# A change to a kernel

A Trainium2 kernel in raw Bass. Each change is traced through the code before it is run; then its result is given, and at the end why.

## The inputs

The reference program's inputs, by name, type and shape:

~~~text
x: float32 [16, 128, 256]
ctx_1024: float32 [16, 128, 256]
mask_1x1xSxS2_if1: int32 [1, 1, 128, 128]
mask_BxSxS2_fk0: float32 [16, 128, 128]
g_xattn: float32 [2]
g_ffn: float32 [2]
L0_xattn_Wq: float32 [256, 256]
L0_xattn_bq: float32 [256]
L0_xattn_Wk: float32 [256, 256]
L0_xattn_bk: float32 [256]
L0_xattn_Wv: float32 [256, 256]
L0_xattn_bv: float32 [256]
L0_xattn_Wo: float32 [256, 256]
L0_xattn_bo: float32 [256]
L0_ffn_Wg: float32 [8, 256, 256]
L0_ffn_Wu: float32 [8, 256, 256]
L0_ffn_Wd: float32 [8, 256, 256]
L0_ffn_Wr: float32 [256, 8]
L0_ffn_temperature: float32 [1]
L1_xattn_Wq: float32 [256, 256]
L1_xattn_bq: float32 [256]
L1_xattn_Wk: float32 [256, 256]
L1_xattn_bk: float32 [256]
L1_xattn_Wv: float32 [256, 256]
L1_xattn_bv: float32 [256]
L1_ffn_wg: float32 [256, 8]
L1_ffn_w1: float32 [8, 256, 1024]
L1_ffn_w2: float32 [8, 1024, 256]
~~~

## The kernel

This version passes the check below. Parts that the changes do not touch are left out, as marked.

~~~python
import math
from contextlib import ExitStack
import numpy as np
import concourse.bass as bass
from concourse import mybir
ALU = mybir.AluOpType
ACT = mybir.ActivationFunctionType
AX = mybir.AxisListType
F32 = mybir.dt.float32
F32R = mybir.dt.float32r
BF16 = mybir.dt.bfloat16
I32 = mybir.dt.int32
P = 128
B, S, D = 16, 128, 256
K2 = D // P
H, DH = 16, 16
T = B * S
GB = 4
G = B // GB
GT = GB * S
UNITS = 2 * B
# ... lines 22 to 26 left out
NH = B // 2
STEPS = B + 5
F1 = 1024
CAP = T // E
# ... lines 31 to 56 left out
        self.sem, self.per = sem, per
    def credit(self, eng):
        eng.sem_inc(self.sem, self.per)
    def now(self, g, n):
        return g * self.per + (self.per + n)
# ... lines 62 to 65 left out
class Steps(Signal):
    def __init__(self, sem, per):
        super().__init__(sem, per)
        self.last = 0
    def done(self, ins):
        ins.then_inc(self.sem, 1)
        self.last += 1
        return self.last
def block_kernel(nc, x, ctxT, maskf, mask0, gx, gf, wa0, bcols, bv0, bo0, w0, wrs, temp, wa1, bv1,
                 w1, w2, const, out, slots, kept):
    with ExitStack() as ctx:
        def sem(name):
            return ctx.enter_context(nc.semaphore(name))
        def sb(name, cols, dt=F32):
            return ctx.enter_context(nc.sbuf_tensor(name, [P, cols], dt))
        psum = ctx.enter_context(nc.psum_tensor("psum", [P, 8, 512], F32))
        ps = psum
        MX, ST, TL, GA, UP, DN = 0, 2, 4, 5, 6, 7
        x_all = sb("x_all", B * ROW).rearrange("p (t c) -> p t c", c=ROW)
# ... lines 85 to 136 left out
        w4 = [[w.rearrange("p (a n) -> p a n", a=2) for w in pair(2 * 2048)] for _ in range(2)]
        diT = [[w.rearrange("p (k c) -> p k c", k=K2) for w in pair(K2 * CAP)] for _ in range(2)]
        h4 = [[w.rearrange("p (f c) -> p f c", f=8) for w in pair(8 * CAP)] for _ in range(2)]
# ... lines 140 to 194 left out
        tok_idx = sb("tok_idx", B, I32)
# ... lines 196 to 199 left out
        raw4 = [fcut(4096).rearrange("p (a n) -> p a n", a=2) for _ in range(2)]
        xd = [fcut(D) for _ in range(2)]
        yo = [[fcut(D) for j in range(2)] for i in range(2)]
# ... lines 203 to 213 left out
        def alone(eng):
            eng.sem_inc(s_passed, 1)
# ... lines 216 to 254 left out
        s_disp = sem("rows_dispatched")
        c3_hi, c3_lo = signal("ctx3_high", 1), signal("ctx3_low", 1)
        na, nat = signal("xn2_ready", GB), signal("xn2_transposed", GB)
        na_hi, na_lo = signal("xn2T_high", 2), signal("xn2T_low", 2)
        nb, nbt = signal("xn3_ready", GB), signal("xn3_transposed", GB)
        nb_hi, nb_lo = signal("xn3T_high", 2), signal("xn3T_low", 2)
        pk3, pv3, pq3 = signal("k1_projected", 2), signal("v1_projected", 2), signal("q1_projected", 2)
        k1_ok, v1_ok, q1_ok = signal("k1_ready", 2), signal("v1_ready", 2), signal("q1_ready", 2)
        s1 = signal("scores1_ready", 1)
        s1m, m1 = signal("scores1_masked", 1), signal("max1_ready", 1)
        e1 = signal("probs1_ready", GB)
        t1 = signal("probs1_transposed", 1)
        p1_ok = signal("probs1T_ready", 1)
        a1 = signal("attn1_ready", 2)
        x3 = signal("x3_ready", GB)
        l1, l1c, l1t = signal("logits1_ready", 1), signal("logits1_copied", 1), signal("logits1_transposed", 1)
        ex1, r1e = signal("gate_shift_ready", 1), signal("gate_exp_ready", 1)
        oh1, loc1 = signal("onehot_ready", 1), signal("places_ready", 1)
# ... lines 273 to 279 stand in the diff
        xd_t = signal("slots_transposed", 2)
        di_hi, di_lo = signal("slotsT_high", 2), signal("slotsT_low", 2)
        h1, h1_hi, h1_lo = signal("hidden_ready", 16), signal("hidden_high", 16), signal("hidden_low", 16)
        d4 = signal("expert1_out_ready", 2)
        y4 = signal("rows_out_ready", 2)
# ... lines 285 to 290 stand in the diff
            return t[:, :, 2 * c * P:(2 * c + 2) * P].rearrange("p k (b t) -> p b k t", b=2)
        def slot_cols(t):
            return t.rearrange("p k (b t) -> p b k t", b=2)
        def in_bank(i):
            return ps[:, i, :].rearrange("p (b k t) -> p b k t", b=2, k=K2)
        def halves(i):
            return ps[:, i, :].rearrange("p (m t) -> p m t", m=2)
        def front(i):
            return ps[:, i, 0:2 * P].rearrange("p (k t) -> p k t", k=K2)
        def x1_bank(b):
            return DN if b < GB - 1 else TL
        def experts_of(b):
            return 2 * (b - GB) - 1, 2 * (b - GB)
        def routed_at(b):
            return b // GB - 1 if b % GB == 0 and 0 < b // GB <= G else None
        def norm_at(b):
# ... lines 307 to 316 left out
        def _(sp):
# ... lines 318 to 338 left out
            for i, b in enumerate((bv0, bo0, bv1)):
# ... lines 340 to 347 left out
            x_load(2, 4, B)
# ... lines 349 to 367 left out
            def ctx_load(g):
                sp.wait_ge(c3_lo.sem, c3_lo.before(g, 1))
                alone(sp)
                sp.wait_ge(c3_hi.sem, c3_hi.before(g, 1))
                alone(sp)
                sp.dma_start(c_in, ctxT[:, bass.ds(g * GT, GT)].rearrange("(k p) t -> p k t", p=P)).then_inc(s_c3, 16)
            def mask_load(g):
                sp.wait_ge(s1m.sem, s1m.before(g, 1))
                alone(sp)
                sp.dma_start(mask, maskf[bass.ds(g * GB, GB)].rearrange("b q k -> q b k")).then_inc(s_m3, 16)
            def base_out(g):
                sp.wait_ge(x3.sem, x3.now(g, GB))
                alone(sp)
                sp.dma_start(out[bass.ds(g * GB, GB)].rearrange("b s d -> s b d"), x_all[:, bass.ds(g * GB, GB), 0:D]
                             ).then_inc(s_base, 16)
            def load4(i, e):
                sp.dma_start(raw4[i][:, 0, :].rearrange("p (k n) -> p k n", k=K2),
                             w1[e].rearrange("e (k p) n -> p (e k) n", p=P)).then_inc(s_raw4[i], 16)
                sp.dma_start(raw4[i][:, 1, :].rearrange("p (f n) -> p f n", f=8),
                             w2[e].rearrange("e (f p) n -> p (e f) n", p=P)).then_inc(s_raw4[i], 16)
            for b in range(STEPS):
                h = (b + 1) // 2 + 1
                if b == STEPS - 3:
                    sp.wait_ge(pv, B)
# ... lines 392 to 398 left out
                    if 0 <= n < E:
                        keep(n)
                    if E <= n + 2 < NF:
                        gate_up_load(n + 2)
                    if E <= n + 1 < NF:
                        down_load(n + 1)
            sp.wait_ge(hl, 2 * NF)
            mask_load(0)
            with sp.Fori(0, G - 1) as g:
                ctx_load(g + 1)
                mask_load(g + 1)
                base_out(g)
            sp.wait_ge(c3_lo.sem, c3_lo.total(G))
            sp.wait_ge(s1m.sem, s1m.total(G))
            load4(0, slice(0, 1))
            base_out(G - 1)
# ... lines 415 to 424 stand in the diff
                    sp.wait_ge(w4_hi.sem, w4_hi.now(g, 2 * i + 2))
                    alone(sp)
                    sp.wait_ge(w4_l1.sem, w4_l1.now(g, i + 1))
                    alone(sp)
                    sp.wait_ge(w4_l2.sem, w4_l2.now(g, i + 1))
                    alone(sp)
                    load4(i, bass.ds(2 * g + 2 + i, 1))
        @block.scalar
        def _(act):
            for s in (c3_hi,):
                s.credit(act)
            def ctx_high(h):
                act.wait_ge(s_c[h % 2], 16 * (h // 2) + 16)
                if h >= 2:
                    act.wait_ge(pj_k, 2 * (h - 2) + 2)
                    act.wait_ge(pj_v, h - 1)
                act.activation(cH[h % 2][0], c_half[h % 2], ACT.Copy).then_inc(c_hi, 1)
            def xn_high(h, bank):
# ... lines 443 to 445 left out
                act.activation(slot_cols(xH[h % 2][0]), in_bank(bank), ACT.Copy).then_inc(xt_hi, 1)
            def k_high(h, bank):
                act.wait_ge(pj_k, 2 * h + 2)
                for m in range(2):
# ... lines 450 to 452 left out
                    act.activation(kT[h % 2][0][:, m, :], halves(bank)[:, m, :], ACT.Identity, bias=biasc[:, 2 + m:3 + m]
                                   ).then_inc(k_hi, 1)
            def q_high(h, bank):
                act.wait_ge(pj_q, 2 * h + 2)
                for m in range(2):
                    if h >= 2:
                        act.wait_ge(sc_q, 4 * (h - 1))
                    act.activation(qT[h % 2][:, m, :], halves(bank)[:, m, :], ACT.Identity, bias=biasc[:, m:m + 1]
# ... lines 461 to 553 left out
            for b in range(GB, STEPS):
# ... lines 555 to 559 left out
                if b <= B:
# ... lines 561 to 563 left out
                if b < B:
# ... lines 565 to 569 left out
                if b <= B:
# ... lines 571 to 578 left out
                if b < B:
# ... lines 580 to 584 left out
                if b <= B and group is None:
# ... lines 586 to 599 left out
                if runs(fb):
                    h_high(fb, 1)
                if group is not None:
                    sigmoid_exp(group)
            for s in (w4_hi, na_hi, nb_hi, k1_ok, q1_ok, e1, p1_ok, l1c, r1e):
                s.credit(act)
            def split(g, i, a):
                act.wait_ge(s_raw4[i], 32 * g + 32)
                if not isinstance(g, int) or (g, i) != (0, 0):
                    act.wait_ge(d4.sem, d4.before(g, i + 1))
                act.activation(w4[i][0][:, a, :], raw4[i][:, a, :], ACT.Copy).then_inc(w4_hi.sem, 1)
            def turn3(ga, gb, gn):
                if gb is not None:
                    act.wait_ge(t1.sem, t1.now(gb, 1))
                    act.wait_ge(a1.sem, a1.before(gb, 2))
                    act.activation(p1T, ps[:, 4, :].rearrange("p (b q) -> p b q", b=GB), ACT.Copy).then_inc(p1_ok.sem, 1)
# ... lines 616 to 621 stand in the diff
                        act.wait_ge(pq3.sem, pq3.before(ga, 2))
                        act.activation(two_seqs(xnT[0], c), in_bank(2 + c), ACT.Copy).then_inc(na_hi.sem, 1)
                    for m in range(2):
                        act.wait_ge(pk3.sem, pk3.now(ga, m + 1))
                        act.wait_ge(s1.sem, s1.before(ga, 1))
                        act.activation(k1[:, m, :], ps[:, m, :], ACT.Identity, bias=biasc[:, 6 + m:7 + m]).then_inc(k1_ok.sem, 1)
                    for m in range(2):
                        act.wait_ge(pq3.sem, pq3.now(ga, m + 1))
                        act.activation(q1[:, m, :], ps[:, m, :], ACT.Identity, bias=bq1s[:, m:m + 1], scale=1.0 / 16
                                       ).then_inc(q1_ok.sem, 1)
                if gb is not None:
                    for c in range(2):
                        act.wait_ge(nbt.sem, nbt.now(gb, 2 * c + 2))
                        act.wait_ge(l1.sem, l1.before(gb, 1))
                        act.activation(two_seqs(xnT_b[0], c), in_bank(6 + c), ACT.Copy).then_inc(nb_hi.sem, 1)
                if gn is not None:
# ... lines 638 to 642 left out
                if ga is not None:
                    act.wait_ge(m1.sem, m1.now(ga, 1))
                    act.wait_ge(x3.sem, x3.before(ga, GB))
# ... lines 646 to 660 left out
                act.wait_ge(h1.sem, h1.before(g, 8 * i + 8))
                act.activation(slot_cols(diT[i][0]), in_bank(6 + i), ACT.Copy).then_inc(di_hi.sem, 1)
            def hidden(g, i, f):
                if f == 0:
                    act.wait_ge(d4.sem, d4.before(g, i + 1))
                act.wait_ge(h1.sem, h1.now(g, 8 * i + f + 1))
                act.activation(h4[i][0][:, f, :], ps[:, f % 4, 0:CAP], ACT.Relu).then_inc(h1_hi.sem, 1)
            def turn(g, last):
                for i in range(2):
                    nxt = (g, 1) if i == 0 else (g + 1, 0)
                    more = i == 0 or not last
                    for f in range(8):
                        hidden(g, i, f)
                        if more and f == 1:
                            split(*nxt, 0)
# ... lines 676 to 682 stand in the diff
            turn(E // 2 - 1, True)
        @block.vector
        def _(dve):
            su = s_setup
            for s in (na, dsa):
                s.credit(dve)
            def step(ins):
                dve.wait_ge(vs.sem, vs.done(ins))
            def weights_low(n):
                m = ORDER0[n]
                dve.wait_ge(s_wa_hi, n + 1)
                dve.tensor_tensor(wa[1][:, m, :, :], wa0_raw[:, m, :, :], wa[0][:, m, :, :], ALU.subtract).then_inc(s_wa_lo, 1)
            def constants_ready():
                dve.wait_ge(s_const, 16)
                su.done(dve.tensor_copy(parity[:, 1:2], cst[:, C_ODD:C_ODD + 1]))
                su.done(dve.tensor_scalar(parity[:, 0:1], cst[:, C_ODD:C_ODD + 1], -1.0, 1.0, ALU.mult, ALU.add))
                su.done(dve.tensor_scalar(neg_ident[:, :], ident, -1.0, None, ALU.mult))
                su.done(dve.tensor_copy(ident_b[:, :], ident))
            def masks_ready():
                dve.wait_ge(s_mask0, 16)
                su.done(dve.tensor_scalar(hide, mask0_raw, 0.0, HIDDEN, ALU.is_equal, ALU.mult))
                su.done(dve.tensor_scalar(ones_r[:, :], ident, 0.0, 1.0, ALU.mult, ALU.add))
                su.done(dve.memset(ones_b[:, :], 1.0))
                su.done(dve.tensor_copy(tri_b[:, :], cst[:, C_TRI:C_TRI + P]))
            def values_ready():
                for p in range(2):
                    su.done(dve.memset(v0[p][:, :, :, DH + 1:32], 0.0))
                    su.done(dve.memset(v0[p][:, :, :, DH:DH + 1], 1.0))
# ... lines 711 to 713 left out
            def fill_ready():
                su.done(dve.memset(fill[:, 0:ROW - 1], 0.0))
                dve.memset(fill[:, ROW - 1:ROW], float(2 * T)).then_inc(s_fill, 1)
            def small_ready():
                for i in range(2):
                    su.done(dve.memset(wr[i].bitcast(F32), 0.0))
                dve.wait_ge(su.sem, su.last)
                su.done(dve.tensor_copy(wr[0][:, :, :, 0:E], wr_raw))
                su.done(dve.memset(ones_before[:, :], 0.0))
                su.done(dve.tensor_copy(tokn[:, :], cst[:, C_TOK:C_TOK + 2 * GB]))
                su.done(dve.tensor_scalar(bq1s[:, :], biasc[:, 4:6], 1.0 / 16, None, ALU.mult))
                su.done(dve.reciprocal(scal[:, 5:6], scal[:, 4:5]))
                dve.wait_ge(su.sem, su.last)
                dve.tensor_tensor(wr[1][:, :, :, 0:E], wr_raw, wr[0][:, :, :, 0:E], ALU.subtract).then_inc(s_wr, 1)
# ... lines 728 to 732 left out
            def normalise(b, n, dst, done):
                dve.tensor_scalar(dst, x_all[:, b, 0:D], mv[:, n, 0:1], rstd[:, n:n + 1], ALU.subtract, ALU.mult
                                  ).then_inc(done, 1)
            def moments0(h):
                dve.wait_ge(s_x[min(h, 2)], 16)
                for i in range(2):
                    vs.done(dve.bn_stats(stats[:, i, :], x_all[:, 2 * h + i, 0:D]))
                dve.wait_ge(vs.sem, vs.last)
                for i in range(2):
                    vs.done(dve.bn_aggr(mv[:, i, :], stats[:, i, :]))
                dve.wait_ge(vs.sem, vs.last)
# ... lines 744 to 754 left out
            def xn_low(h, bank):
                dve.wait_ge(xt_hi, h + 1)
                dve.tensor_tensor(slot_cols(xH[h % 2][1]), in_bank(bank), slot_cols(xH[h % 2][0]), ALU.subtract).then_inc(xt_lo, 1)
            def k_low(h, bank):
                dve.wait_ge(k_hi, 2 * h + 2)
                for m in range(2):
                    dve.scalar_tensor_tensor(kT[h % 2][1][:, m, :], halves(bank)[:, m, :], biasc[:, 2 + m:3 + m],
                                             kT[h % 2][0][:, m, :], ALU.add, ALU.subtract).then_inc(k_lo, 1)
            def v_add(h, bank):
                dve.wait_ge(pj_v, h + 1)
                dve.tensor_tensor(v0[h % 2][:, :, :, 0:DH], ps[:, bank, :].rearrange("p (b h d) -> p b h d", b=2, d=DH),
                                  bv0r.rearrange("p (o h d) -> p o h d", o=1, d=DH).to_broadcast([P, 2, H, DH]), ALU.add
                                  ).then_inc(v_ok, 1)
            def q_low(h, bank):
                dve.wait_ge(q_hi, 2 * h + 2)
                for m in range(2):
                    if h:
                        dve.wait_ge(q_m, 4 * (h - 1) + 2 * m + 2)
                    dve.scalar_tensor_tensor(qL[:, m, :], halves(bank)[:, m, :], biasc[:, m:m + 1], qT[h % 2][:, m, :],
                                             ALU.add, ALU.subtract).then_inc(q_lo, 1)
# ... lines 775 to 794 left out
            def o_low(b):
                dve.wait_ge(oT_hi, b + 1)
                dve.tensor_tensor(oT[1], front(TL), oT[0], ALU.subtract).then_inc(oT_lo, 1)
# ... lines 798 to 820 left out
            def x1_low(b):
                dve.wait_ge(x1_hi, b + 1)
                sel = slice(b % GB * P, (b % GB + 1) * P)
                dve.tensor_tensor(xnF[b // GB % 2][1][:, :, sel], front(x1_bank(b)), xnF[b // GB % 2][0][:, :, sel],
                                  ALU.subtract).then_inc(x1_lo, 1)
# ... lines 826 to 830 left out
            def h_low(n, m):
                i = 2 * n + m
                dve.wait_ge(hh, i + 1)
                dve.tensor_tensor(hT[n % 2][1][:, m, :], gu[i % 2], hT[n % 2][0][:, m, :], ALU.subtract).then_inc(hl, 1)
            def accumulate(n, half):
# ... lines 836 to 841 left out
                for j in range(2):
                    t = 2 * half + j
                    ins = dve.scalar_tensor_tensor(x_all[:, g * GB + t, 0:D], ps[:, DN, j * D:(j + 1) * D],
                                                   w_exp[g % 2][:, t, e:e + 1], x_all[:, g * GB + t, 0:D], ALU.mult, ALU.add)
                    if j:
                        ins.then_inc(ac, 1)
                    else:
                        vs.done(ins)
# ... lines 850 to 853 left out
            def seq(ins):
                dve.wait_ge(re_step.sem, re_step.done(ins))
# ... lines 856 to 900 left out
            def x_norm3(g):
                dsa.last = 0
                if isinstance(g, int):
                    dve.wait_ge(ac, 2 * E)
                    dve.wait_ge(x1t, B)
# ... lines 906 to 910 left out
            def moments3(steps, g, half):
                for b in range(GB):
                    alone(dve)
                    steps.done(dve.bn_stats(st3[:, half * GB + b, :], x_of(g, b)))
                dve.wait_ge(steps.sem, steps.now(g, steps.last))
                for b in range(GB):
                    alone(dve)
                    steps.done(dve.bn_aggr(mv3[:, half * GB + b, :], st3[:, half * GB + b, :]))
                dve.wait_ge(steps.sem, steps.now(g, steps.last))
            def root3(steps, g, half):
                sel = slice(half * GB, (half + 1) * GB)
                reciprocal_root(dve, lambda ins: dve.wait_ge(steps.sem, steps.now(g, steps.done(ins))),
                                mv3[:, sel, 1:2].rearrange("p n o -> p (n o)"), rstd3[:, sel], newton3[:, sel])
            def normalise3(g, b, half, xn3, turned, sig):
# ... lines 925 to 927 left out
                dve.tensor_scalar(xn3[b], x_of(g, b), mv3[:, n, 0:1], rstd3[:, n:n + 1], ALU.subtract, ALU.mult
# ... lines 929 to 940 left out
            dve.wait_ge(su.sem, su.last)
# ... lines 942 to 977 left out
            for b in range(GB, STEPS):
# ... lines 979 to 981 left out
                if b < B:
# ... lines 983 to 985 left out
                if b <= B:
# ... lines 987 to 991 left out
                if b <= B:
# ... lines 993 to 1004 left out
                if b <= B:
# ... lines 1006 to 1008 left out
                if b <= B:
# ... lines 1010 to 1015 left out
                if b + 1 < B:
                    maximum(2 * b + 2)
                if group is not None or b % 2 and b <= B:
# ... lines 1019 to 1025 left out
                if b <= B and group is None and b % 2 == 0:
# ... lines 1027 to 1038 left out
                    else:
                        q_low(nxt, TL)
                if runs(fb):
                    h_mult(fb, 1)
                if group is not None:
                    routing_z(group)
                if ahead:
                    if b % 2:
                        xn_low(nxt, TL)
                    else:
                        v_add(nxt, TL)
                if runs(fb):
                    h_low(fb, 1)
                if group is not None:
                    distance(group)
                if runs(fb - 1):
# ... lines 1055 to 1060 stand in the diff
                def seqb(ins):
                    dve.wait_ge(dsb.sem, dsb.now(gb, dsb.done(ins)))
                if gb is not None:
                    dve.wait_ge(e1.sem, e1.now(gb, GB))
                    seqb(dve.reciprocal(gsc, sum1))
                    seqb(dve.tensor_scalar(gsc, gsc, tgate[:, 1:2], None, ALU.mult))
                if ga is not None:
                    for c in range(2):
                        dve.wait_ge(na_hi.sem, na_hi.now(ga, c + 1))
                        dve.tensor_tensor(two_seqs(xnT[1], c), in_bank(2 + c), two_seqs(xnT[0], c), ALU.subtract
                                          ).then_inc(na_lo.sem, 1)
                if gb is not None:
                    for b in range(GB):
                        dve.wait_ge(a1.sem, a1.now(gb, b // 2 + 1))
                        dve.scalar_tensor_tensor(x_of(gb, b), ps[:, 6 + b // 2, (b % 2) * D:(b % 2 + 1) * D], gsc[:, b:b + 1],
                                                 x_of(gb, b), ALU.mult, ALU.add).then_inc(x3.sem, 1)
                    dve.wait_ge(x3.sem, x3.now(gb, GB))
                    moments3(dsb, gb, 1)
                    root3(dsb, gb, 1)
                    for b in range(GB):
                        normalise3(gb, b, 1, xn_b, nbt, nb)
                if ga is not None:
                    for c in range(2):
                        dve.wait_ge(pv3.sem, pv3.now(ga, c + 1))
                        dve.wait_ge(a1.sem, a1.before(ga, 2))
                        dve.tensor_tensor(v1[:, 2 * c:2 * c + 2, :], ps[:, 2 + c, :].rearrange("p (b n) -> p b n", b=2),
                                          bv1r.rearrange("p (o n) -> p o n", o=1).to_broadcast([P, 2, D]), ALU.add
                                          ).then_inc(v1_ok.sem, 1)
                if gb is not None:
                    seqb(dve.tensor_copy(x_all[:, bass.ds(gb * GB, GB), D:D + 1], rstd3[:, GB:2 * GB].rearrange("p (b o) -> p b o", o=1)))
                    seqb(dve.scalar_tensor_tensor(x_all[:, bass.ds(gb * GB, GB), D + 1:D + 2], mv3[:, GB:2 * GB, 0:1], -1.0,
                                                  rstd3[:, GB:2 * GB].rearrange("p (b o) -> p b o", o=1), ALU.mult, ALU.mult))
                    seqb(dve.tensor_copy(x_all[:, bass.ds(gb * GB, GB), D + 3:D + 4], tokn[:, 0:GB].rearrange("p (b o) -> p b o", o=1)))
                    for c in range(2):
# ... lines 1095 to 1100 stand in the diff
                    dve.wait_ge(t1.sem, t1.before(ga, 1))
                    dve.scalar_tensor_tensor(sc1, mask, NEG, ps[:, 4, :].rearrange("p (b k) -> p b k", b=GB), ALU.mult, ALU.add
                                             ).then_inc(s1m.sem, 1)
                    dve.wait_ge(s1m.sem, s1m.now(ga, 1))
                    dve.wait_ge(e1.sem, e1.before(ga, GB))
                    dve.tensor_reduce(nmax, sc1, AX.X, ALU.max).then_inc(dsm.sem, 1)
                    dve.wait_ge(dsm.sem, dsm.now(ga, 1))
                    dve.tensor_scalar(nmax, nmax, -1.0, None, ALU.mult).then_inc(m1.sem, 1)
                lp = ps[:, 5, 0:GB * E].rearrange("p (b e) -> p b e", e=E)
                top, rank, gate, row, place, own = (r3s[i] for i in range(6))
                def over8(col):
                    return col.rearrange("p (t o) -> p t o", o=1).to_broadcast([P, GB, E])
                def pick_expert():
                    dve.wait_ge(l1t.sem, l1t.now(gb, 1))
                    seqb(dve.tensor_reduce(top, lp, AX.X, ALU.max))
                    seqb(dve.tensor_tensor(r3[0], lp, over8(top), ALU.is_equal))
# ... lines 1117 to 1119 left out
                    dve.tensor_tensor(r3[2], lp, over8(top), ALU.subtract).then_inc(ex1.sem, 1)
                    dve.wait_ge(ex1.sem, ex1.now(gb, 1))
                    dve.tensor_tensor(oh_b[:, :, :], r3[0], over8(rank), ALU.is_equal).then_inc(oh1.sem, 1)
                def pick_place():
# ... lines 1124 to 1126 left out
                    seqb(dve.scalar_tensor_tensor(row, rank, -float(CAP), own, ALU.mult, ALU.add))
# ... lines 1128 to 1135 left out
                    seqb(dve.tensor_tensor(row, row, place, ALU.add))
                    seqb(dve.scalar_tensor_tensor(row, place, float(CAP), row, ALU.is_lt, ALU.mult))
                    dve.tensor_tensor(tok_idx[:, bass.ds(gb * GB, GB)], row, tokn[:, GB:2 * GB], ALU.add).then_inc(dest.sem, 1)
                    dve.wait_ge(dest.sem, dest.now(gb, 1))
                    seqb(dve.tensor_tensor(ones_before[:, :], ones_before[:, :], counted[:, :], ALU.add))
                    seqb(dve.tensor_scalar(tokn[:, :], tokn[:, :], float(GT), None, ALU.add))
                if ga is not None:
                    mask_and_max()
                if gn is not None:
                    x_norm3(gn)
                if gb is not None:
                    pick_expert()
                    pick_place()
                assert dsb.last in (0, DSB), dsb.last
            turn3(0, None, 1)
            with dve.Fori(0, G - 2) as g:
                turn3(g + 1, g, g + 2)
            turn3(G - 1, G - 2, None)
# ... lines 1154 to 1159 stand in the diff
                        else xs[:, 4 * g + 2 * i + j, :]
                    dve.wait_ge(xd_t.sem, xd_t.now(g, 1) if i else xd_t.before(g, 2))
                    dve.tensor_scalar(xd[j], row[:, 0:D], row[:, D:D + 1], row[:, D + 1:D + 2], ALU.mult, ALU.add
                                      ).then_inc(xd_ok.sem, 1)
            def slots_low(g, i):
                dve.wait_ge(di_hi.sem, di_hi.now(g, i + 1))
                dve.tensor_tensor(slot_cols(diT[i][1]), in_bank(6 + i), slot_cols(diT[i][0]), ALU.subtract
                                  ).then_inc(di_lo.sem, 1)
            def split_w2(g, i):
                dve.wait_ge(w4_hi.sem, w4_hi.now(g, 2 * i + 2))
                dve.tensor_tensor(w4[i][1][:, 1, :], raw4[i][:, 1, :], w4[i][0][:, 1, :], ALU.subtract).then_inc(w4_l2.sem, 1)
            def hidden_low(g, i, f):
# ... lines 1172 to 1184 stand in the diff
                    ins.then_inc(y4.sem if j else ds4.sem, 1)
            def turn(g, last):
                for i in range(2):
# ... lines 1188 to 1203 stand in the diff
            with dve.Fori(0, E // 2 - 1) as g:
                turn(g, False)
            turn(E // 2 - 1, True)
        @block.tensor
        def _(pe):
            for s in (nat, pv3):
                s.credit(pe)
            THREE = ((0, 0), (0, 1), (1, 0))
            def product(dst, left, right, last_of=None):
                n = 0
                for k in range(K2):
                    for i, j in THREE:
                        mm = pe.matmul(dst, left(i, k), right(j, k), start=(n == 0), stop=(n == 3 * K2 - 1))
                        n += 1
                return mm
            def k_project(h, bank):
                pe.wait_ge(c_hi, h + 1)
                pe.wait_ge(c_lo, h + 1)
                for m in range(2):
                    product(ps[:, bank, m * HT:(m + 1) * HT], lambda i, k: wa[i][:, 1, k, m * P:(m + 1) * P],
                            lambda j, k: cH[h % 2][j][:, k, :]).then_inc(pj_k, 1)
            def v_project(h, bank):
                pe.wait_ge(c_lo, h + 1)
                for s in range(2):
                    mm = product(ps[:, bank, s * D:(s + 1) * D], lambda i, k: cH[h % 2][i][:, k, s * P:(s + 1) * P],
                                 lambda j, k: wa[j][:, 2, k, :])
                mm.then_inc(pj_v, 1)
            def xn_transpose(h, bank):
                pe.wait_ge(ln0, 2 * h + 2)
                for s in range(2):
                    for k in range(K2):
                        mm = pe.transpose(ps[:, bank, s * 256 + k * P:s * 256 + (k + 1) * P], xn0[s][:, k * P:(k + 1) * P], ident)
                mm.then_inc(xt_tr, 1)
            def q_project(h, bank):
                pe.wait_ge(xt_lo, h + 1)
                for m in range(2):
                    product(ps[:, bank, m * HT:(m + 1) * HT], lambda i, k: wa[i][:, 0, k, m * P:(m + 1) * P],
# ... lines 1241 to 1255 left out
            def scores_for_max(u):
# ... lines 1257 to 1261 left out
                for m in range(2):
                    for j in range(2):
                        r = 32 * (2 * gp + j)
                        mm = pe.matmul(ps[:, MX + j, m * 256:(m + 1) * 256], qT[h % 2][r:r + 32, m, t:t + P],
                                       kM[h % 2][r:r + 32, m, :, t:t + P], start=False, stop=True, skip_group_check=True)
                mm.then_inc(sc_q, 1)
# ... lines 1268 to 1280 left out
            def shift(u):
                pe.wait_ge(dg, u + 1)
                for j in range(2):
                    mm = pe.matmul(ps[:, ST + j, :], ones_r[:, :], diag[:, 4 * j:4 * j + 4, :],
                                   start=False, stop=True, skip_group_check=True)
                mm.then_inc(sc_k, 1)
# ... lines 1287 to 1294 left out
            def values(b):
# ... lines 1296 to 1306 left out
                for gp in range(2):
                    for j in range(2):
                        c = 2 * gp + j
                        for s in range(4):
                            head = (s // 2) * 8 + c * 2 + s % 2
                            mm = pe.matmul(ps[32 * s:32 * s + 32, TL, c * P:(c + 1) * P], v0[h % 2][:, b % 2, head, :],
                                           probs[gp][:, 4 * j + s, :], start=True, stop=True, skip_group_check=True)
                mm.then_inc(pv, 1)
            def o_transpose(b):
                pe.wait_ge(o_raw, b + 1)
                for c in range(4):
                    mm = pe.transpose(ps[:, TL, c * P:(c + 1) * P], oT_raw[:, c, :], ident)
                mm.then_inc(o_tr, 1)
            def o_back(b):
                pe.wait_ge(o_n, b + 1)
                for k in range(K2):
                    mm = pe.transpose(ps[:, TL, k * P:(k + 1) * P], o_tok[:, k * P:(k + 1) * P], ident)
                mm.then_inc(o_nt, 1)
# ... lines 1325 to 1327 left out
            def x1_transpose(b):
# ... lines 1329 to 1331 left out
                for k in range(K2):
                    mm = pe.transpose(ps[:, x1_bank(b), k * P:(k + 1) * P], xn1[:, k * P:(k + 1) * P], ident)
                mm.then_inc(x1t, 1)
# ... lines 1335 to 1351 left out
            def down(n, half):
# ... lines 1353 to 1360 left out
                for j in range(2):
                    t = 2 * half + j
                    mm = product(ps[:, DN, j * D:(j + 1) * D], lambda a, k: hT[n % 2][a][:, k, t * P:(t + 1) * P],
                                 lambda c, k: w2s[n % 2][c][:, GU + k * D:GU + (k + 1) * D])
                mm.then_inc(dn, 1)
# ... lines 1366 to 1368 left out
            def logits0_transpose(g):
                pe.wait_ge(lgc, g + 1)
                for t in range(GB):
                    mm = pe.transpose(ps[:, MX + 1, t * E:(t + 1) * E], lgT[0:E, t * P:(t + 1) * P], ident[0:E, 0:E])
                mm.then_inc(lgt, 1)
# ... lines 1374 to 1387 left out
            def first_piece(b, bank):
                h = (b + 1) // 2 + 1
                if b % 2:
                    k_project(h, bank)
                else:
                    q_project(h, bank)
            def second_piece(b, bank):
                h = (b + 1) // 2 + 1
                if b % 2:
                    xn_transpose(h, bank)
                else:
                    v_project(h, bank)
# ... lines 1400 to 1422 left out
            for b in range(GB, STEPS):
                fa, fb = experts_of(b)
                nxt = (b + 1) // 2 + 1
                if 1 <= b <= B:
                    values(b - 1)
                if b < B:
# ... lines 1429 to 1431 left out
                if 1 <= b <= B:
# ... lines 1433 to 1435 left out
                if 1 <= b <= B:
# ... lines 1437 to 1442 left out
                if 1 <= b <= B:
# ... lines 1444 to 1446 left out
                if b < B:
# ... lines 1448 to 1465 left out
                elif b <= B:
# ... lines 1467 to 1492 left out
            pe.wait_ge(x1_lo, B)
            pe.wait_ge(r_z, G)
            pe.wait_ge(s_wa1_lo, 1)
            def turn3(ga, gb):
                def transposes3(g, b, xn3, bank, sig, done):
                    pe.wait_ge(sig.sem, sig.now(g, b + 1))
                    for k in range(K2):
                        mm = pe.transpose(ps[:, bank + b // 2, (b % 2) * 256 + k * P:(b % 2) * 256 + (k + 1) * P],
                                          xn3[b][:, k * P:(k + 1) * P], ident)
                    mm.then_inc(done.sem, 1)
                if gb is not None:
                    for b in range(GB):
                        pe.wait_ge(e1.sem, e1.now(gb, b + 1))
                        mm = pe.transpose(ps[:, 4, b * P:(b + 1) * P], sc1[:, b, :], ident)
                    mm.then_inc(t1.sem, 1)
                def k1_project():
                    pe.wait_ge(c3_hi.sem, c3_hi.now(ga, 1))
                    pe.wait_ge(c3_lo.sem, c3_lo.now(ga, 1))
                    pe.wait_ge(q1_ok.sem, q1_ok.before(ga, 2))
# ... lines 1512 to 1516 left out
                if ga is not None:
                    pe.wait_ge(v1_ok.sem, v1_ok.before(ga, 2))
                    for b in range(GB):
                        transposes3(ga, b, xn_a, 2, na, nat)
                if gb is not None:
# ... lines 1522 to 1525 left out
                    for b in range(GB):
                        mm = pe.matmul(ps[:, 6 + b // 2, (b % 2) * D:(b % 2 + 1) * D], p1T[:, b, :], v1[:, b, :], start=True, stop=True)
                        if b % 2:
                            mm.then_inc(a1.sem, 1)
                if ga is not None:
                    if gb is not None:
                        k1_project()
                    pe.wait_ge(na_hi.sem, na_hi.now(ga, 2))
                    pe.wait_ge(na_lo.sem, na_lo.now(ga, 2))
                    for c in range(2):
                        for i in range(2):
                            b = 2 * c + i
                            mm = product(ps[:, 2 + c, i * D:(i + 1) * D], lambda i, k: cT[i][:, k, b * P:(b + 1) * P],
                                         lambda j, k: wa[j][:, 2, k, :])
                        mm.then_inc(pv3.sem, 1)
                    pe.wait_ge(k1_ok.sem, k1_ok.now(ga, 2))
# ... lines 1542 to 1547 left out
                if ga is not None:
                    pe.wait_ge(q1_ok.sem, q1_ok.now(ga, 2))
                    if gb is None:
                        pe.wait_ge(ac, 2 * NF)
                    else:
                        pe.wait_ge(p1_ok.sem, p1_ok.before(ga, 1))
                    for b in range(GB):
                        for k in range(2):
                            mm = pe.matmul(ps[:, 4, b * P:(b + 1) * P], q1[:, k, b * P:(b + 1) * P], k1[:, k, b * P:(b + 1) * P],
                                           start=(k == 0), stop=(k == 1))
                    mm.then_inc(s1.sem, 1)
# ... lines 1559 to 1563 left out
                if gb is not None:
                    pe.wait_ge(l1c.sem, l1c.now(gb, 1))
                    alone(pe)
                    for b in range(GB):
                        mm = pe.transpose(ps[:, 5, b * E:(b + 1) * E], lg1T[0:E, b * P:(b + 1) * P], ident[0:E, 0:E])
                    mm.then_inc(l1t.sem, 1)
# ... lines 1570 to 1582 left out
            for s in (xd_t, h1, d4):
                s.credit(pe)
            def slots_transposed(g, i):
                pe.wait_ge(xd_ok.sem, xd_ok.now(g, 2 * i + 2))
                pe.wait_ge(di_lo.sem, di_lo.before(g, i + 1))
                for j in range(2):
                    for k in range(K2):
                        mm = pe.transpose(ps[:, 6 + i, j * 256 + k * P:j * 256 + (k + 1) * P], xd[j][:, k * P:(k + 1) * P], ident)
                mm.then_inc(xd_t.sem, 1)
            def hidden(g, i, f):
                n = 8 * i + f
                if f == 0:
                    pe.wait_ge(di_hi.sem, di_hi.now(g, i + 1))
                    pe.wait_ge(di_lo.sem, di_lo.now(g, i + 1))
                    pe.wait_ge(w4_hi.sem, w4_hi.now(g, 2 * i + 1))
                    pe.wait_ge(w4_l1.sem, w4_l1.now(g, i + 1))
# ... lines 1599 to 1605 stand in the diff
                for j in range(2):
                    for f in range(8):
                        if j == 0:
                            pe.wait_ge(h1_lo.sem, h1_lo.now(g, 8 * i + f + 1))
# ... lines 1610 to 1615 stand in the diff
                    for f in range(8):
# ... lines 1617 to 1623 stand in the diff
            turn(E // 2 - 1, True)
        @block.gpsimd
        def _(pool):
            for s in (c3_lo, w4_l1, out_left):
                s.credit(pool)
            def ctx0_low(h):
                pool.wait_ge(c_hi, h + 1)
                pool.tensor_tensor(cH[h % 2][1], c_half[h % 2], cH[h % 2][0], ALU.subtract).then_inc(c_lo, 1)
            def k_masks(h):
                for m in range(2):
                    pool.wait_ge(k_hi, 2 * h + m + 1)
                    if h >= 2:
                        pool.wait_ge(sc_q, 4 * (h - 1))
                    pool.tensor_tensor(kM[h % 2][:, m, :, :], kT[h % 2][0][:, m:m + 1, :].to_broadcast([P, 2, HT]),
                                       parity[:, :].rearrange("p (r o) -> p r o", o=1).to_broadcast([P, 2, HT]), ALU.mult
                                       ).then_inc(k_m, 1)
# ... lines 1640 to 1646 left out
            def gate_up_split(n):
# ... lines 1648 to 1654 left out
                pool.tensor_tensor(w2s[i][1][:, 0:GU], raw[i][:, 0:GU], w2s[i][0][:, 0:GU], ALU.subtract).then_inc(gu_lo, 1)
            def down_split(n):
# ... lines 1657 to 1661 left out
                pool.tensor_tensor(w2s[i][1][:, GU:W2C], raw[i][:, GU:W2C], w2s[i][0][:, GU:W2C], ALU.subtract
# ... lines 1663 to 1673 left out
            for b in range(STEPS):
                fa, fb = experts_of(b)
                nxt = (b + 1) // 2 + 1
                if b < B:
# ... lines 1678 to 1684 left out
                if 0 < b < B:
                    x_with_bias(b)
                if b + 1 < B:
# ... lines 1688 to 1691 left out
                if b == 2:
                    pool.wait_ge(s_fill, 1)
                    pool.dma_start(slots[0:T, :].rearrange("(t p) c -> p t c", p=P),
                                   fill[:, :].rearrange("p (o c) -> p o c", o=1).to_broadcast([P, T // P, ROW])
                                   ).then_inc(s_disp, 16)
# ... lines 1697 to 1706 left out
            pool.wait_ge(wo, B)
            pool.tensor_copy(wa[0][:, 0:3, :, :], wa1_raw).then_inc(s_wa1_hi, 1)
            pool.wait_ge(s_wa1_hi, 1)
            pool.tensor_tensor(wa[1][:, 0:3, :, :], wa1_raw, wa[0][:, 0:3, :, :], ALU.subtract).then_inc(s_wa1_lo, 1)
            def split_w1(g, i):
                pool.wait_ge(w4_hi.sem, w4_hi.now(g, 2 * i + 1))
                pool.tensor_tensor(w4[i][1][:, 0, :], raw4[i][:, 0, :], w4[i][0][:, 0, :], ALU.subtract).then_inc(w4_l1.sem, 1)
            def ctx_low(g):
                pool.wait_ge(c3_hi.sem, c3_hi.now(g, 1))
                pool.tensor_tensor(cT[1], c_in, cT[0], ALU.subtract).then_inc(c3_lo.sem, 1)
            def dispatch(g):
                pool.wait_ge(dest.sem, dest.now(g, 1))
                for t in range(g * GB, g * GB + GB):
                    pool.indirect_dma_start(out=slots[:, :], out_offset=bass.IndirectOffsetOnAxis(ap=tok_idx[:, t:t + 1], axis=0),
                                            in_=x_all[:, t, :], in_offset=None).then_inc(s_disp, 16)
            ctx_low(0)
            pool.wait_ge(s_disp, 16)
            for g in range(1, G):
                ctx_low(g)
# ... lines 1726 to 1739 stand in the diff
                                            ).then_inc(s_sc[i], 16)
            def rows_have_left(g, i):
                pool.wait_ge(s_sc[i], 32 * g + 32)
                alone(pool)
                pool.sem_inc(out_left.sem, 1)
            def turn(g, last):
                for i in range(2):
                    scatter(g, i)
                    if not last:
                        split_w1(g + 1, i)
                    rows_have_left(g, i)
            split_w1(0, 1)
            with pool.Fori(0, E // 2 - 1) as g:
                turn(g, False)
            turn(E // 2 - 1, True)
            for i in range(2):
                pool.wait_ge(s_sc[i], 32 * (E // 2))
def layout(inputs):
    a = {k: np.asarray(v) for k, v in inputs.items()}
    mask0 = a["mask_1x1xSxS2_if1"][0, 0]
    rows = np.arange(D).reshape(2, 4, 2, DH).transpose(1, 0, 2, 3).reshape(-1)
    return {
# ... lines 1762 to 1764 left out
        "wa0": np.stack([a["L0_xattn_Wq"].T, a["L0_xattn_Wk"].T, a["L0_xattn_Wv"].T, a["L0_xattn_Wo"].T[rows]]),
# ... lines 1766 to 1774 left out
def kernel(**inputs):
# ... lines 1776 to 1783 left out
    out = nc.dram_tensor("out", (B, S, D), F32, kind="ExternalOutput").ap()
# ... lines 1785 to 1789 left out
~~~

## The check

Each version is built for the chip and then run in the instruction-level simulator with its race detector on. The run must end, and the outputs must be finite and agree with the reference within bounds. A version can fail by a data race, a semaphore race, a deadlock, NaN or inf, wrong values, a read of memory that it has not written, or a refusal by the build. The simulator fills memory that was never written with NaN and refuses most reads of bytes that still belong to an earlier tile.

## Change 1, to the kernel above

~~~diff
--- before.py
+++ after.py
@@ -273,7 +273,7 @@
         dest = signal("rows_ready", 1)
         dsa, dsb = Steps(sem("vector_step3a"), DSA), Steps(sem("vector_step3b"), DSB)
         dsm = Steps(sem("vector_max_step3"), 1)
-        s_xs = [sem("first_slots_loaded"), sem("other_slots_loaded")]
+        s_xs = [sem(f"{n}_slots_loaded") for n in ("first", "second", "other")]
         s_raw4 = [sem(f"expert1_weights_loaded{i}") for i in range(2)]
         w4_hi, w4_l1, w4_l2 = signal("expert1_high", 4), signal("expert1_w1_low", 2), signal("expert1_w2_low", 2)
         xd_ok = signal("slots_normalised", 4)
@@ -285,6 +285,7 @@
         idx4 = signal("row_numbers_ready", 2)
         out_left = signal("rows_out_left", 2)
         s_sc = [sem(f"rows_scattered{i}") for i in range(2)]
+        d4_first = sem("last_out_first_tile_ready")
         ds4 = Steps(sem("vector_step4"), 2)
         block = ctx.enter_context(nc.Block())
         def two_seqs(t, c):
@@ -415,10 +416,10 @@
             sp.wait_ge(s_disp, 16 * B + 16)
             sp.wait_ge(s_base, 16 * G)
             sp.wait_ge(dsb.sem, dsb.total(G))
-            for n, tiles in enumerate((slice(0, 4), slice(4, B))):
+            for n, tiles in enumerate((slice(0, 2), slice(2, 4), slice(4, B))):
                 sp.dma_start(xs[:, tiles, :], slots[tiles.start * P:tiles.stop * P, :].rearrange("(t p) c -> p t c", p=P)
                              ).then_inc(s_xs[n], 16)
-                if n == 0:
+                if n == 1:
                     load4(1, slice(1, 2))
             with sp.Fori(0, E // 2 - 1) as g:
                 for i in range(2):
@@ -616,6 +617,7 @@
                     if ga is None:
                         act.wait_ge(a1.sem, a1.total(G))
                         split(0, 0, 0)
+                        split(0, 0, 1)
                 if ga is not None:
                     for c in range(2):
                         act.wait_ge(nat.sem, nat.now(ga, 2 * c + 2))
@@ -676,7 +678,6 @@
                     if more:
                         slots_high(*nxt)
                         split(*nxt, 1)
-            split(0, 0, 1)
             slots_high(0, 0)
             with act.Fori(0, E // 2 - 1) as g:
                 turn(g, False)
@@ -1055,6 +1056,9 @@
                     accumulate(fb - 1, 1)
             for s in (nb, na_lo, nb_lo, v1_ok, s1m, m1, x3, ex1, oh1, dest, dsm, dsb):
                 s.credit(dve)
+            def first_split(a, done):
+                dve.wait_ge(w4_hi.sem, w4_hi.now(0, a + 1))
+                dve.tensor_tensor(w4[0][1][:, a, :], raw4[0][:, a, :], w4[0][0][:, a, :], ALU.subtract).then_inc(done, 1)
             dve.wait_ge(ac, 2 * NF)
             def turn3(ga, gb, gn):
                 dsb.last = 0
@@ -1095,6 +1099,8 @@
                         dve.wait_ge(nb_hi.sem, nb_hi.now(gb, c + 1))
                         dve.tensor_tensor(two_seqs(xnT_b[1], c), in_bank(6 + c), two_seqs(xnT_b[0], c), ALU.subtract
                                           ).then_inc(nb_lo.sem, 1)
+                    if ga is None:
+                        first_split(0, w4_l1.sem)
                 def mask_and_max():
                     dve.wait_ge(s1.sem, s1.now(ga, 1))
                     dve.wait_ge(s_m3, 16 * ga + 16)
@@ -1154,6 +1160,8 @@
             turn3(None, G - 1, None)
             for s in (xd_ok, di_lo, w4_l2, h1_lo, y4, ds4, idx4):
                 s.credit(dve)
+            dve.wait_ge(s_disp, 16 * B + 16)
+            first_split(1, w4_l2.sem)
             def slots_norm(g, i):
                 for j in range(2):
                     row = xs[:, bass.ds(4 * g + 2 * i + j, 1), :].rearrange("p a c -> p (a c)") if not isinstance(g, int) \
@@ -1172,13 +1180,18 @@
                 dve.wait_ge(h1_hi.sem, h1_hi.now(g, 8 * i + f + 1))
                 dve.scalar_tensor_tensor(h4[i][1][:, f, :], ps[:, f % 4, 0:CAP], 0.0, h4[i][0][:, f, :], ALU.max, ALU.subtract
                                          ).then_inc(h1_lo.sem, 1)
-            def rows_out(g, i):
-                dve.wait_ge(d4.sem, d4.now(g, i + 1))
+            def rows_out(g, i, last):
+                if last:
+                    dve.wait_ge(d4_first, 1)
+                else:
+                    dve.wait_ge(d4.sem, d4.now(g, i + 1))
                 dve.wait_ge(out_left.sem, out_left.before(g, i + 1))
                 t = 4 * g + 2 * i
                 sel = slice(t, t + 2) if isinstance(g, int) else bass.ds(t, 2)
                 dve.tensor_copy(out_idx[i][:, :].rearrange("p (a o) -> p a o", o=1), xs[:, sel, D + 3:D + 4]).then_inc(idx4.sem, 1)
                 for j in range(2):
+                    if last and j:
+                        dve.wait_ge(d4.sem, d4.now(g, i + 1))
                     row = xs[:, t + j, :] if isinstance(g, int) else xs[:, bass.ds(t + j, 1), :].rearrange("p a c -> p (a c)")
                     ins = dve.scalar_tensor_tensor(yo[i][j], ps[:, 4 + i, j * D:(j + 1) * D], row[:, D + 2:D + 3],
                                                    row[:, 0:D], ALU.mult, ALU.add)
@@ -1188,16 +1201,14 @@
                     nxt = (g, 1) if i == 0 else (g + 1, 0)
                     more = i == 0 or not last
                     if more:
-                        if i == 1:
-                            dve.wait_ge(s_xs[1], 16)
+                        dve.wait_ge(s_xs[1 + i], 16)
                         slots_norm(*nxt)
                     for f in range(8):
                         hidden_low(g, i, f)
                     if more:
                         slots_low(*nxt)
                         split_w2(*nxt)
-                    rows_out(g, i)
-            split_w2(0, 0)
+                    rows_out(g, i, last and i == 1)
             dve.wait_ge(s_xs[0], 16)
             slots_norm(0, 0)
             slots_low(0, 0)
@@ -1599,7 +1610,7 @@
                 pe.wait_ge(h1_lo.sem, h1_lo.now(g, n - 3) if n >= 4 else h1_lo.before(g, 16 - 3 + n))
                 product(ps[:, f % 4, 0:CAP], lambda a, k: w4[i][a][:, 0, k * F1 + f * P:k * F1 + (f + 1) * P],
                         lambda b, k: diT[i][b][:, k, :]).then_inc(h1.sem, 1)
-            def down4(g, i):
+            def down4(g, i, last):
                 pe.wait_ge(w4_hi.sem, w4_hi.now(g, 2 * i + 2))
                 pe.wait_ge(w4_l2.sem, w4_l2.now(g, i + 1))
                 pe.wait_ge(y4.sem, y4.before(g, i + 1))
@@ -1610,6 +1621,8 @@
                         for n, (a, b) in enumerate(THREE):
                             mm = pe.matmul(ps[:, 4 + i, j * D:(j + 1) * D], h4[i][a][:, f, j * P:(j + 1) * P],
                                            w4[i][b][:, 1, f * D:(f + 1) * D], start=(f == 0 and n == 0), stop=(f == 7 and n == 2))
+                    if last and j == 0:
+                        mm.then_inc(d4_first, 1)
                 mm.then_inc(d4.sem, 1)
             def turn(g, last):
                 for i in range(2):
@@ -1617,7 +1630,7 @@
                         hidden(g, i, f)
                     if i == 0 or not last:
                         slots_transposed(*((g, 1) if i == 0 else (g + 1, 0)))
-                    down4(g, i)
+                    down4(g, i, last and i == 1)
             slots_transposed(0, 0)
             with pe.Fori(0, E // 2 - 1) as g:
                 turn(g, False)
@@ -1726,14 +1739,13 @@
                 if g >= 2:
                     dispatch(g - 2)
             dispatch(G - 2)
-            split_w1(0, 0)
             dispatch(G - 1)
             def scatter(g, i):
-                pool.wait_ge(y4.sem, y4.now(g, i + 1))
-                pool.wait_ge(ds4.sem, ds4.now(g, i + 1))
                 pool.wait_ge(idx4.sem, idx4.now(g, i + 1))
                 alone(pool)
-                for j in range(2):
+                for j, rows in enumerate((ds4, y4)):
+                    pool.wait_ge(rows.sem, rows.now(g, i + 1))
+                    alone(pool)
                     pool.indirect_dma_start(out=out.rearrange("b s d -> (b s) d"),
                                             out_offset=bass.IndirectOffsetOnAxis(ap=out_idx[i][:, j:j + 1], axis=0),
                                             in_=yo[i][j], in_offset=None, bounds_check=T - 1, oob_is_err=False
~~~

### Trace

1. The diff, hunk by hunk.
- `s_xs` grows from two semaphores to three.
- New semaphore `d4_first`.
- SP loads `xs` in three DMAs, tiles 0:2, 2:4, 4:16; `load4(1, ...)` now follows n == 1.
- ACT: `split(0, 0, 1)` moves into the last `turn3`, after `split(0, 0, 0)`; its old call is removed. Touches `w4[0][0]`, `raw4[0]`, `w4_hi`.
- DVE: new `first_split(a, done)` writes `w4[0][1][:, a, :]`; called with `w4_l1` inside the last `turn3`, and with `w4_l2` after a new wait on `s_disp`.
- DVE `rows_out` gains `last`: waits `d4_first` before j = 0 and `d4` before j = 1; reads `ps[:, 4 + i, ...]`.
- DVE `turn` waits `s_xs[1 + i]`; `split_w2(0, 0)` is removed.
- PE `down4` gains `last` and increments `d4_first` after j = 0.
- Pool: `split_w1(0, 0)` is removed; `scatter` waits `ds4` or `y4` per j.

2. The constants. `slots` is loaded as 16 tiles and a trip uses rows `4 * g + 2 * i + j`, so E // 2 = 4 trips, E = 8, CAP = 2048 / 8 = 256. This agrees with `CAP = T // E` and `ps[:, f % 4, 0:CAP]` fitting in 512 columns.

3. `s_xs`. Does each `slots_norm` wait for the DMA holding its rows? `slots_norm(0, 0)` reads tiles 0, 1 after `s_xs[0] >= 16`: slice(0, 2). In `turn(0)`, i = 0 gives nxt = (0, 1), tiles 2, 3, after `s_xs[1] >= 16`: slice(2, 4). i = 1 gives nxt = (1, 0), tiles 4, 5, after `s_xs[2] >= 16`: slice(4, 16). On trip 2, i = 0 reads tiles 10, 11; `s_xs[2]` was already waited on trip 0. Each semaphore receives exactly one DMA, so 16 means fully landed. `rows_out` reads of `xs` come later on the same engine than those waits. Every tile is covered.

4. `w4_hi` counts. per = 4, credit 4, `now(0, n) = 4 + n`. ACT credits before `turn3`, then `split(0, 0, 0)` makes 5 and `split(0, 0, 1)` makes 6. `first_split(0)` waits 5, `first_split(1)` waits 6. The increment order is as before: no other `w4_hi` increment lies between the old and new place of `split(0, 0, 1)`. It waits `s_raw4[0] >= 32`, both DMAs of `load4(0, ...)`, and sits behind `act.wait_ge(a1.sem, a1.total(G))` like its neighbour. Whether `w4[0][0][:, 1, :]` aliases a buffer still live in the last `turn3` depends on `pair`, which is left out; nothing is concluded from it.

5. Can the new wait in DVE's last `turn3` close a cycle? `first_split(0)` needs ACT's `split(0, 0, 0)`, which needs `a1.total(G)` from PE and `load4(0)` from SP. SP issues `load4(0, slice(0, 1))` after `c3_lo.total(G)` and `s1m.total(G)`; `s1m` comes from DVE's `mask_and_max` in the previous `turn3(G - 1, G - 2, None)`. `a1` precedes DVE's own `a1.now(gb, ...)` waits earlier in the same turn. None of these needs a DVE instruction after `first_split(0)`, so the chain resolves.

6. `w4_l1`. per = 2, credited by Pool at the very start of its stream (value 2). DVE's `first_split(0, w4_l1.sem)` makes 3, which PE's `hidden(0, 0, 0)` waits for as `now(0, 1) = 3`. Pool's `split_w1(0, 1)` makes 4. Could Pool's increment arrive first and meet the wait for 3? `split_w1(0, 1)` waits `w4_hi.now(0, 3) = 7`, ACT's `split(0, 1, 0)`, issued after `hidden(0, 0, 1)`, which waits `h1` from PE, which itself waited `w4_l1 >= 3`. So Pool's increment follows that wait. Credit before DVE's increment: Pool's credit precedes `ctx_low(0)`, on which the whole of stage 3 depends. The value 3 has one source.

7. `w4_l2`. DVE credits 2, waits `s_disp >= 16 * B + 16 = 272` (one fill DMA plus 16 dispatches, the full total, the same value SP waits for), then `first_split(1)` makes 3. `down4(0, 0)` waits `now(0, 1) = 3`; `split_w2(0, 1)` makes 4. The removed `split_w2(0, 0)` carried only the wait `w4_hi.now(0, 2) = 6`, which `first_split(1)` keeps. The last dispatch needs `dest` from `pick_place`, earlier in DVE's stream, so 272 is reachable. Operands are three SBUF tensors, all from partition 0.

8. Pool `scatter`. j = 0 waits `ds4.now(g, i + 1)`, j = 1 waits `y4.now(g, i + 1)`. In `rows_out`, `ins.then_inc(y4.sem if j else ds4.sem, 1)` puts `ds4` on the write of `yo[i][0]` and `y4` on `yo[i][1]`. Each DMA thus waits for its own source, and `idx4` guards `out_idx[i]`. The removed `split_w1(0, 0)` took only its `w4_hi >= 5` wait, now on DVE. Both halves are ordered.

9. `d4_first`. It is incremented once, in `turn(3, True)` with i = 1, outside `Fori`, and waited once for 1. The count is sound. The question is what DVE touches when it passes.

10. The last `down4(3, 1, True)`. For j = 0 it writes `ps[:, 5, 0:256]` with 8 × 3 = 24 matmuls; the last carries `mm.then_inc(d4_first, 1)`. For j = 1 it writes `ps[:, 5, 256:512]` with 24 more, and only the last of those increments `d4`. Both halves lie in bank 5: 512 fp32 columns, 2 KiB, on all 128 partitions since the stationary slice `h4[i][a][:, f, j * P:(j + 1) * P]` has 128 columns. The `h1_lo` waits are under `if j == 0`, so no wait stands between the j = 0 and j = 1 matmuls.

11. DVE in `rows_out(3, 1, True)` waits `d4_first >= 1` and `out_left.before(3, 2)`, copies `out_idx[1]`, then for j = 0 issues `scalar_tensor_tensor(yo[1][0], ps[:, 5, 0:256], ...)`. The wait on `d4.now(3, 2)` is under `if last and j`, so it guards j = 1 only. Does anything order the j = 0 read against PE's j = 1 writes? `out_left` comes from Pool's earlier scatter and says nothing of PE's progress. PE's `y4.before(g, i + 1)` wait refers to trip 2 and precedes both halves. PE waits on neither `ds4` nor `y4` of this trip. So a VectorE read of bank 5 and TensorE writes into bank 5, same quadrants, have no ordering edge either way. The Trainium skill, "PSUM — Partial Sum Buffer", states that two engines on one bank × quadrant collide even at disjoint columns, and that guarding has to be by bank × quadrant, not by address. The bytes are disjoint; the bank is shared.

12. Weighing. Steps 3 to 9 show consistent counts, no cycle and no doubtful increment; the aliasing behind `pair` is left out and carries no part of the verdict. The one fault the printed lines show is step 11: on the last trip DVE reads `ps[:, 5, 0:256]` after `d4_first` while 24 matmuls write `ps[:, 5, 256:512]`. The missing edge exists on every schedule. The forecast is a PSUM bank conflict reported as a data race near the end of the run.

Verdict before the run: it fails with a data race (chance of passing: 14 in 100).

### Result

The version failed with a data race.

~~~text
PsumBankConflict: PSUM bank conflict (core 0): DVE READ(psum) and the earlier PE WRITE(psum) both use PSUM bank 5, partitions 0-31, and nothing orders them: the earlier instruction is PE instruction #4257 and engine DVE is only synchronized with PE instructions through #4236.
Prior Instruction I-9230 :  PE Matmult out=[dt.float32@psum_set+2816:[[4096, 128], [1, 256]]] in=[dt.float32r@arena_set+11776:[[33792, 128], [1, 256]], dt.float32r@arena_set+26240:[[33792, 128], [1, 128]]] start_tensor_calc=False stop_tensor_calc=False tile_size=(128, 128) tile_position=(0, 0) 
Current Instruction I-4618 : DVE TensorScalarPtr out=[dt.float32@work_set+9216:[[11712, 128], [1, 256]]] in=[dt.float32@psum_set+2560:[[4096, 128], [1, 256]], dt.float32@x_all_set+3898:[[4160, 128], [1, 1]], dt.float32@x_all_set+3640:[[4160, 128], [1, 256]]] op0=AluOpType.mult reverse0=False op1=AluOpType.add reverse1=False apply_transpose=False is_tensor_scalar_addr=False is_scalar_tensor_tensor=True is_tensor_tensor_scan=False negate_second_output=False  update:S[vector_step4]++1
~~~

## Trying a fix

Step 11 found this fault. DVE reads `psum_set+2560`, bank 5 columns 0 to 255; PE #4257 writes `+2816`, columns 256 to 511, and `d4_first` orders DVE only through #4236. The second half needs another bank; bank 6 is already drained.

~~~diff
--- before.py
+++ after.py
@@ -1194,5 +1194,5 @@
                         dve.wait_ge(d4.sem, d4.now(g, i + 1))
                     row = xs[:, t + j, :] if isinstance(g, int) else xs[:, bass.ds(t + j, 1), :].rearrange("p a c -> p (a c)")
-                    ins = dve.scalar_tensor_tensor(yo[i][j], ps[:, 4 + i, j * D:(j + 1) * D], row[:, D + 2:D + 3],
+                    ins = dve.scalar_tensor_tensor(yo[i][j], ps[:, 4 + i + (j if last else 0), j * D:(j + 1) * D], row[:, D + 2:D + 3],
                                                    row[:, 0:D], ALU.mult, ALU.add)
                     ins.then_inc(y4.sem if j else ds4.sem, 1)
@@ -1620,5 +1620,5 @@
                             pe.wait_ge(h1_lo.sem, h1_lo.now(g, 8 * i + f + 1))
                         for n, (a, b) in enumerate(THREE):
-                            mm = pe.matmul(ps[:, 4 + i, j * D:(j + 1) * D], h4[i][a][:, f, j * P:(j + 1) * P],
+                            mm = pe.matmul(ps[:, 4 + i + (j if last else 0), j * D:(j + 1) * D], h4[i][a][:, f, j * P:(j + 1) * P],
                                            w4[i][b][:, 1, f * D:(f + 1) * D], start=(f == 0 and n == 0), stop=(f == 7 and n == 2))
                     if last and j == 0:
~~~

The last `down4` writes j = 1 to bank 6, so the early DVE read has bank 5 alone. Bank 6 last held the transposes for (3, 0); `hidden(3, 0, 0)` waited for `di_hi` and `di_lo`, hence for both readers, and no later transpose uses it. DVE reads bank 6 after `d4`. No count or space changes. A fault in the final scatters could still have been hidden, but their waits match their sources. Chance of passing: 93 in 100.

The patched version passed the check.

The pass confirms that moving the second half removes the reported conflict and that no other fault stops the check; the patched version was not run on a chip. The patch cures the fault: the early read of bank 5 may still overlap the j = 1 matmuls, which now write bank 6. It adds no wait and gives up no overlap. Bank 7 would also do, since `hidden(3, 1, 0)` waits for its two readers.

## Why change 1 failed

The rule is in the message and in the Trainium skill, "PSUM — Partial Sum Buffer": two engines must not use one bank × quadrant unordered, even at disjoint columns. In the original kernel `dve.wait_ge(d4.sem, d4.now(g, i + 1))` preceded both reads.

By that page a chip is harmed when the accesses overlap in time: a collision error, status 1004, and mostly wrong data for the reader.

The trace in hindsight. Steps 10 and 11 decided it, with the right bank, columns and pair of accesses.

One false remark in step 11: `out_left` "says nothing of PE's progress". Pool's `rows_have_left(2, 1)` follows `split_w1(3, 1)`, which waits on ACT's `split(3, 1, 0)`, issued after `hidden(3, 0, 1)`. So it shows PE inside trip 3 at i = 0, though short of the j = 1 matmuls; the finding stands.

Step 2 inferred E = 8, and step 11 read `before` as the previous trip, both defined in left-out lines. The patched version keeps the moved splits, so the aliasing doubt of step 4 raised no report in the simulator.

To carry over. When a change adds an earlier semaphore so that a reader starts on part of a matmul output, check which PSUM bank and quadrants the matmuls after that increment still write: where they share a bank and a quadrant with the read and nothing else orders them, disjoint columns are no separation. If the later part moves to another bank, check that its matmuls are ordered after that bank's last reader, by a wait on PE or through a chain of waits.
